# A change to a kernel

A Trainium2 kernel in raw Bass for eight cores. Each change is traced through the code before it is run; then its result is given, and at the end why.

## The inputs

From the reference program:

~~~python
kernel_name = 'mk_xattn_seq_d2_seqx_r8_bd6df9'
~~~

The reference program's inputs, by name, type and shape, before any split over the cores:

~~~text
x: float32 [4, 256, 256]
ctx_2048: float32 [4, 512, 256]
L0_xattn_w_q: float32 [256, 256]
L0_xattn_w_k: float32 [256, 256]
L0_xattn_w_v: float32 [256, 256]
L0_xattn_w_o: float32 [256, 256]
L0_xattn_alpha: float32 []
L1_xattn_ln1_scale: float32 [256]
L1_xattn_ln1_offset: float32 [256]
L1_xattn_wq1: float32 [256, 2048]
L1_xattn_bq1: float32 [2048]
L1_xattn_wk1: float32 [256, 2048]
L1_xattn_bk1: float32 [2048]
L1_xattn_wv1: float32 [256, 2048]
L1_xattn_bv1: float32 [2048]
L1_xattn_wo1: float32 [2048, 256]
L1_xattn_bo1: float32 [256]
L1_xattn_bias_k1: float32 [1, 1, 16, 128]
L1_xattn_bias_v1: float32 [1, 1, 16, 128]
L1_xattn_ln2_scale: float32 [256]
L1_xattn_ln2_offset: float32 [256]
L1_xattn_wq2: float32 [256, 2048]
L1_xattn_bq2: float32 [2048]
L1_xattn_wk2: float32 [256, 2048]
L1_xattn_bk2: float32 [2048]
L1_xattn_wv2: float32 [256, 2048]
L1_xattn_bv2: float32 [2048]
L1_xattn_wo2: float32 [2048, 256]
L1_xattn_bo2: float32 [256]
L1_xattn_bias_k2: float32 [1, 1, 16, 128]
L1_xattn_bias_v2: float32 [1, 1, 16, 128]
L1_xattn_ln_mlp_scale: float32 [256]
L1_xattn_ln_mlp_offset: float32 [256]
L1_xattn_w_fc1: float32 [256, 1024]
L1_xattn_b_fc1: float32 [1024]
L1_xattn_w_fc2: float32 [1024, 256]
L1_xattn_b_fc2: float32 [256]
~~~

## The kernel

This version passes the check below. Parts that the changes do not touch are left out, as marked.

~~~python
from contextlib import ExitStack
import numpy as np
import concourse.bass as bass
import concourse.mybir as mybir
from concourse.bass_utils import run_bass_kernel_spmd
F32 = mybir.dt.float32
F32R = mybir.dt.float32r
ALU = mybir.AluOpType
ACT = mybir.ActivationFunctionType
AX_X = mybir.AxisListType.X
P = 128
CORES = 8
B, LQ, D = 4, 256, 256
T = 512
HEADS, DH = 16, 128
F = 1024
LAYERS = 2
QN = B * LQ // CORES
DC, TC, FC = D // P, T // P, F // P
PAIRS = HEADS // 2
PW = 2 * DH
EPS = 1e-5
SCALE0 = float(D) ** -0.5
SCALE = float(DH) ** -0.5
HI, LO = 0, 1
PASSES = ((HI, LO), (HI, HI), (LO, HI))
WK, WQ, WV, WO = range(4)
PART = 2 * PW
HALF = 2 * PART
UP_BLOCK = 1 + LAYERS * PAIRS
DOWN_BLOCK = UP_BLOCK + 1
BLOCKS = DOWN_BLOCK + 1
SLOTS = (5, 4)
AHEAD = (5, 2)
RAW_SLOTS = 3
ROW_SLOTS = 3
LO_PIECES = 4
KEY_PAIRS = (5, 6)
S0, S1, G, Q, C, X = range(6)
KEY_BANKS = ((S1, S0, G, C, S1, X, G, C, X, G), (Q, G, Q, S0, S1, G, C, S0, G, C, X, G))
OUT_KEYS, RSTD_KEYS, LN_KEYS = ((), (3,)), ((1,), (4,)), ((2,), (5,))
ROW_KEYS, QUERY_KEYS, LATE_KEYS, SHIFT_KEYS = ((3,), (6, 7)), ((4,), ()), ((5,), (8,)), ((6, 7), (9,))
FIRST_PAIRS = 3
KEYS_BEHIND_LN = (5, 4)
STEPS = PAIRS + 1
LAST = LAYERS * PAIRS
START_FILL, QUERY_FILL, G_FILL, KEY_FILL = 11, 4, 4, (2, 0, 2, 2, 0, 5, 0, 5)
UP_CHUNKS, UP_W = 4, F // 4
BV, BIAS_V = 0, HEADS
LAYER_COLS = 2 * HEADS
LN_AT = LAYERS * LAYER_COLS
ALPHA_AT = LN_AT + 3 * 2 * DC
VECS = ALPHA_AT + 1
def first_pair(l):
    return 1 + l * PAIRS
def layer_of(n):
    return (n - 1) // PAIRS, (n - 1) % PAIRS
def heads_before(n):
    return 2 * n - 1 if n else 0
def has_keys(n):
    return n > 0 and layer_of(n)[1] < KEY_PAIRS[layer_of(n)[0]]
def keys_before(l):
    return 2 * sum(KEY_PAIRS[:l])
def gs_through(n):
    return sum(not has_keys(m) for m in range(n + 1))
def build_program():
    nc = bass.Bass("TRN2", target_bir_lowering=False)
    def dram(name, shape, kind="ExternalInput"):
        return nc.dram_tensor(name, shape, F32, kind=kind).ap()
# ... lines 70 to 77 left out
    key_row_dram = dram("key_rows", [LAYERS * PAIRS, 2 * PW])
    key_shift_dram = dram("key_shift_rows", [LAYERS * PAIRS, PW], "Internal")
# ... lines 80 to 82 left out
    with ExitStack() as ctx:
        def sb(name, shape, dt=F32):
            return ctx.enter_context(nc.sbuf_tensor(name, shape, dt))
        def ps(name, shape):
            return ctx.enter_context(nc.psum_tensor(name, shape, F32))
        def sem(name):
            return ctx.enter_context(nc.semaphore(name))
# ... lines 90 to 95 left out
        def columns(bank):
            return bank.rearrange("p a h q -> p (a h q)")
# ... lines 98 to 106 left out
        cS = sb("c_parts", [P, 2, TC, D], F32R)
# ... lines 108 to 116 left out
        def pair_columns(parts):
            return parts.rearrange("p s (a h q) -> p s a h q", a=2, h=2)
        last_cmS, last_mixS = pair_columns(kS[:, 1, :, 0]), kS[:, 1, :, 1, 0:PW].rearrange("p s (h q) -> p s h q", h=2)
        geluS = kS[:, 0].rearrange("p s h (f q) -> p s (h f) q", q=QN)
        raw = [sb(f"raw_{s}", [P, RAW_SLOTS, HALF]) for s in ("kq", "vo")]
        cT_raw, c_raw = sb("cT_raw", [P, DC * T]), sb("c_raw", [P, TC * D])
        xT_raw = sb("xT_raw", [P, DC * QN])
        x = sb("x", [QN, D])
        vecs, stage_bias = sb("vecs_sb", [P, VECS]), sb("stage_bias", [P, D])
        pair_rows = sb("pair_rows_sb", [P, ROW_SLOTS, 2, PW])
        key_rows, key_shift = sb("key_rows_sb", [LAYERS * PAIRS, 2 * PW]), sb("key_shift", [LAYERS * PAIRS, PW])
        q_rows, bias_products = sb("q_rows", [QN, PW]), sb("bias_products", [QN, PW])
        probs = cT_raw[:].rearrange("q (h t) -> q h t", h=2)
        xn = result = xT_raw
        spread, mix_sum, v_add = (c_raw[:, i * 2 * QN:(i + 1) * 2 * QN].rearrange("p (a q) -> p a q", a=2) for i in range(3))
        last_v_add = cT_raw[:, 0:PW].rearrange("p (h q) -> p h q", h=2)
        last_x_ps = scores_ps[:, 0].rearrange("p (h s q) -> p h s q", h=2, s=2)
        def cm_parts(n):
            return last_cmS if n == LAST else cmS
        def mix_parts(n):
            return last_mixS if n == LAST else mixS
        def v_add_of(n):
            return last_v_add if n == LAST else v_add
        def x_of(n):
            return last_x_ps if n == LAST else x_ps
# ... lines 142 to 152 left out
        d_xT, d_wq, d_x, d_c, d_vecs, d_rows, d_up_bias, d_out = (sem(f"d_{s}") for s in ("xT", "wq", "x", "c", "vecs", "rows", "up_bias", "out"))
        d_cT, d_key_rows, d_key_shift = sem("d_cT"), sem("d_key_rows"), sem("d_key_shift")
        d_raw = [[sem(f"d_raw_{s}{i}") for i in range(RAW_SLOTS)] for s in ("kq", "vo")]
        d_pair_rows = [sem(f"d_pair_rows{i}") for i in range(ROW_SLOTS)]
        consts_ready, c_in_lo, vo0_lo, vd_ready, key_shift_ready, products_ready, spread_ready, rstd_ready, pool_chain = (
            sem(s) for s in ("consts_ready", "c_in_lo", "vo0_lo", "vd_ready", "key_shift_ready", "products_ready", "spread_ready", "rstd_ready", "pool_chain"))
        w_hi, w_lo = [sem(f"w_{s}_hi") for s in ("kq", "vo")], [sem(f"w_{s}_lo") for s in ("kq", "vo")]
        in_hi, cT_hi, c_in_hi, vo0_hi, vo_hi, first_keys_hi, first_half_ready, first_mix_hi, q_hi, g_hi, k_hi, exp_done, eb_done, t_hi, c_hi, v_add_done, x_hi, gelu_done, gelu_hi = (
            sem(s) for s in ("in_hi", "cT_hi", "c_in_hi", "vo0_hi", "vo_hi", "first_keys_hi", "first_half_ready", "first_mix_hi", "q_hi", "g_hi", "k_hi", "exp_done", "eb_done", "t_hi", "c_hi", "v_add_done", "x_hi", "gelu_done", "gelu_hi"))
        chain, in_lo, cT_lo, vo_lo, first_keys_lo, first_sum_ready, first_mix_lo, q_rows_ready, q_lo, g_lo, k_lo, lb_ready, shift_ready, probs_ready, rz_ready, t_lo, c_lo, first_term_ready, mix_ready, x_lo, x_added, stage_bias_used = (
            sem(s) for s in ("dve_chain", "in_lo", "cT_lo", "vo_lo", "first_keys_lo", "first_sum_ready", "first_mix_lo", "q_rows_ready", "q_lo", "g_lo", "k_lo", "lb_ready", "shift_ready", "probs_ready", "rz_ready",
                             "t_lo", "c_lo", "first_term_ready", "mix_ready", "x_lo", "x_added", "stage_bias_used"))
        warm_ready, var_ready, xn_ready, h_hi, h_full_ready, h_lo, gelu_hi_dve, gelu_lo, result_ready = (
            sem(s) for s in ("warm_ready", "var_ready", "xn_ready", "h_hi", "h_full_ready", "h_lo", "gelu_hi_dve", "gelu_lo", "result_ready"))
        q_done, qT_done, vo_done, first_mix_done, g_done, k_done, s_done, t_done, bc_done, c_done, x_done, o_done, lnT_done, up_done, geluT_done, down_done = (
            sem(s) for s in ("q_done", "qT_done", "vo_done", "first_mix_done", "g_done", "k_done", "s_done", "t_done", "bc_done", "c_done", "x_done", "o_done",
                             "lnT_done", "up_done", "geluT_done", "down_done"))
        IN_XT, IN_WQ, IN_WK = range(3)
        def w_part(n, s, which):
            at = (which % 2) * PART
            return wS[which // 2][:, n % SLOTS[which // 2], s, at:at + PART].rearrange("p (a w) -> p a w", a=2)
        def first_part(s, which):
            return wS[which // 2][:, 0, s, (which % 2) * PART:(which % 2 + 1) * PART]
        def raw_first(which):
            return raw[which // 2][:, 0, (which % 2) * PART:(which % 2 + 1) * PART]
        def vec(l, which, head):
            at = l * LAYER_COLS + which + head
            return vecs[:, at:at + 1]
        def ln_vec(k, which, c):
            at = LN_AT + (2 * k + which) * DC + c
            return vecs[:, at:at + 1]
        def key_head(l, k):
            return keys_before(l) + k, k // 2, k % 2, KEY_BANKS[l][k]
        block = ctx.enter_context(nc.Block())
        @block.sync
        def _(sp):
            def load_half(n, half):
                if n >= RAW_SLOTS:
                    if n == RAW_SLOTS:
                        sp.wait_ge(in_lo, IN_WK + 1) if half == 0 else sp.wait_ge(vo0_lo, 2)
                    else:
                        sp.wait_ge(w_lo[half], n - RAW_SLOTS)
                    if half == 0 and RAW_SLOTS < n <= RAW_SLOTS + FIRST_PAIRS:
                        sp.wait_ge(first_keys_lo, n - RAW_SLOTS)
                sp.dma_start(raw[half][:, n % RAW_SLOTS], w_dram[n, half]).then_inc(d_raw[half][n % RAW_SLOTS], 16)
            def load_rows(n):
                if n > ROW_SLOTS:
                    sp.wait_ge(q_rows_ready, n - ROW_SLOTS)
                    sp.wait_ge(products_ready, n - ROW_SLOTS)
                elif n == 1:
                    sp.wait_ge(d_key_shift, 16)
                sp.dma_start(pair_rows[:, n % ROW_SLOTS, 0], pair_row_dram[n - 1].partition_broadcast(P)).then_inc(d_pair_rows[n % ROW_SLOTS], 16)
                sp.dma_start(pair_rows[:, n % ROW_SLOTS, 1], key_shift_dram[n - 1].partition_broadcast(P)).then_inc(d_pair_rows[n % ROW_SLOTS], 16)
            def load_stage_bias(k):
                if k:
                    sp.wait_ge(stage_bias_used, 1) if k == 1 else sp.wait_ge(x_added, first_pair(1))
                sp.dma_start(stage_bias[:], row_dram[k].partition_broadcast(P)).then_inc(d_rows, 16)
            sp.dma_start(xT_raw[:], xT_dram).then_inc(d_xT, 16)
            sp.dma_start(raw_first(WQ), first_dram[WQ]).then_inc(d_wq, 16)
            sp.dma_start(raw_first(WK), first_dram[WK]).then_inc(d_raw[0][0], 16)
            sp.dma_start(cT_raw[:], cT_dram).then_inc(d_cT, 16)
            load_half(0, 1)
            load_half(1, 0)
            sp.dma_start(c_raw[:], c_dram).then_inc(d_c, 16)
            load_half(2, 0)
            load_half(3, 0)
            sp.dma_start(key_rows[:], key_row_dram).then_inc(d_key_rows, 16)
            sp.dma_start(x[:], x_dram).then_inc(d_x, 16)
            sp.dma_start(vecs[:], vec_dram).then_inc(d_vecs, 16)
            load_half(4, 0)
            sp.wait_ge(key_shift_ready, 1)
            sp.dma_start(key_shift_dram, key_shift[:]).then_inc(d_key_shift, 16)
            load_half(5, 0)
            load_rows(1)
            load_rows(2)
            load_half(1, 1)
            load_stage_bias(0)
            load_rows(3)
            load_half(2, 1)
            for n in range(1, UP_BLOCK):
                if n + AHEAD[0] < BLOCKS:
                    load_half(n + AHEAD[0], 0)
                load_half(n + AHEAD[1], 1)
# ... lines 236 to 239 left out
                if n == UP_BLOCK - 3:
                    sp.wait_ge(q_rows_ready, UP_BLOCK - 1)
                    sp.wait_ge(products_ready, UP_BLOCK - 1)
                    sp.dma_start(up_bias, up_bias_dram[0].partition_broadcast(P)).then_inc(d_up_bias, 16)
            sp.wait_ge(result_ready, 1)
            sp.dma_start(out_dram, result[:]).then_inc(d_out, 16)
            sp.wait_ge(d_out, 16)
        @block.gpsimd
        def _(pool):
            links = [0]
            def link(ins):
                links[0] += 1
                ins.then_inc(pool_chain, 1)
                pool.wait_ge(pool_chain, links[0])
            link(nc.gpsimd.memset(ident[:], 0.0))
            nc.gpsimd.affine_select(out=ident[:], in_=ident[:], compare_op=ALU.not_equal, fill=1.0, base=0,
                                    pattern=[[-1, P]], channel_multiplier=1)
            nc.gpsimd.memset(minus_half[:], -0.5)
            nc.gpsimd.memset(ones[:], 1.0).then_inc(consts_ready, 1)
            pool.wait_ge(consts_ready, 1)
            def split_lo(n, half, first=0):
                pool.wait_ge(w_hi[half], n)
                s = n % SLOTS[half]
                for piece in range(first, LO_PIECES):
                    at = slice(piece * HALF // LO_PIECES, (piece + 1) * HALF // LO_PIECES)
                    ins = nc.gpsimd.tensor_tensor(wS[half][:, s, LO, at], raw[half][:, n % RAW_SLOTS, at], wS[half][:, s, HI, at].bitcast(F32),
                                                  ALU.subtract)
                ins.then_inc(w_lo[half], 1)
            def ln_rstd(k):
                pool.wait_ge(var_ready, k + 1)
                nc.gpsimd.tensor_tensor(rstd[:], var[:], minus_half[:], ALU.pow).then_inc(rstd_ready, 1)
                pool.wait_ge(xn_ready, k + 1)
            def bias_products_of(n):
                if n > 1:
                    pool.wait_ge(lb_ready, n - 1)
                pool.wait_ge(q_rows_ready, n)
                nc.gpsimd.tensor_tensor(bias_products[:], q_rows[:], pair_rows[:, n % ROW_SLOTS, 1], ALU.mult).then_inc(products_ready, 1)
            def spread_weights(n):
                pool.wait_ge(rz_ready, n)
                pool.wait_ge(bc_done, n - 1) if n > 1 else pool.wait_ge(c_in_lo, 2)
                for h in range(2):
                    ins = nc.gpsimd.tensor_scalar(spread[:, h], ones[:], eb[:, n % 2, h:h + 1], rz[:, n % 2, h:h + 1], ALU.mult, ALU.mult)
                ins.then_inc(spread_ready, 1)
            for i in range(2):
                at = slice(i * TC // 2, (i + 1) * TC // 2)
                pool.wait_ge(c_in_hi, 1)
                nc.gpsimd.tensor_tensor(cS[:, LO, at], c_raw[:].rearrange("p (c d) -> p c d", d=D)[:, at], cS[:, HI, at].bitcast(F32),
                                        ALU.subtract).then_inc(c_in_lo, 1)
            pool.wait_ge(d_key_rows, 16)
            nc.gpsimd.tensor_tensor(key_shift[:], key_rows[:, PW:2 * PW], key_rows[:, 0:PW], ALU.subtract).then_inc(key_shift_ready, 1)
            for n in range(1, FIRST_PAIRS + 1):
                split_lo(n, 0, LO_PIECES // 2)
            pool.wait_ge(d_vecs, 16)
            for l in range(LAYERS):
                at = l * LAYER_COLS
                ins = nc.gpsimd.tensor_tensor(vd[:, l], vecs[:, at + BIAS_V:at + BIAS_V + HEADS], vecs[:, at + BV:at + BV + HEADS], ALU.subtract)
            ins.then_inc(vd_ready, 1)
            ln_rstd(0)
            split_lo(4, 0)
            for l in range(LAYERS):
                n0 = first_pair(l)
                if l == 0:
                    split_lo(n0 - 1 + AHEAD[0], 0)
                    bias_products_of(n0)
                    bias_products_of(n0 + 1)
                    split_lo(1, 1)
                    split_lo(n0 - 1 + AHEAD[1], 1)
                else:
                    split_lo(n0 - 1 + AHEAD[0], 0)
                    bias_products_of(n0)
                    if KEY_PAIRS[l] > AHEAD[0]:
                        split_lo(n0 + AHEAD[0], 0)
                    split_lo(n0 - 1 + AHEAD[1], 1)
# ... lines 313 to 328 left out
        def _(act):
            act.wait_ge(consts_ready, 1)
            nc.scalar.activation(warm[:], ones[:, 0:1], ACT.Exp)
            def input_hi(hi, src, arrived):
                act.wait_ge(arrived, 16)
                nc.scalar.activation(hi, src, ACT.Copy).then_inc(in_hi, 1)
            def w0_hi(which):
                input_hi(first_part(HI, which), raw_first(which), d_wq if which == WQ else d_raw[which // 2][0])
            def split_hi(n, half):
                act.wait_ge(d_raw[half][n % RAW_SLOTS], 16 * (n // RAW_SLOTS + 1))
                if n >= SLOTS[half]:
                    if half == 0:
                        used = n - SLOTS[0]
                        if has_keys(used):
                            act.wait_ge(q_done, used + 1)
                        else:
                            act.wait_ge(s_done, heads_before(used + 1))
                    else:
                        act.wait_ge(o_done, n - SLOTS[1] + 1)
                nc.scalar.activation(wS[half][:, n % SLOTS[half], HI], raw[half][:, n % RAW_SLOTS], ACT.Copy).then_inc(w_hi[half], 1)
            def queries_hi(n):
                if n:
                    if n > 1:
                        act.wait_ge(s_done, heads_before(n - 1))
                    act.wait_ge(qT_done, n)
                else:
                    act.wait_ge(q_done, 1)
                nc.scalar.activation(qS[:, n % 2, HI], qT_ps, ACT.Copy).then_inc(q_hi, 1)
            def g_parts_hi(n):
                if n:
                    act.wait_ge(s_done, heads_before(n))
                act.wait_ge(g_done, gs_through(n))
                heads = slice(0, 2 if n else 1)
                nc.scalar.activation(gS[:, HI, :, heads], g_ps[:, :, heads], ACT.Copy).then_inc(g_hi, 1)
            def keys_hi(l, k):
                number, i, h, bank = key_head(l, k)
                act.wait_ge(k_done, number + 1)
                nc.scalar.activation(kS[:, i, HI, h], key_ps[bank], ACT.Copy).then_inc(k_hi, 1)
            def exps(n, h):
                if n:
                    act.wait_ge(t_done, 2 * n)
                act.wait_ge(shift_ready, heads_before(n) + h + 1)
                nc.scalar.activation(probs[:, h], scores_ps[:, h], ACT.Exp, bias=shift[:, n % 2, h:h + 1],
                                     scale=SCALE if n else SCALE0, accum_out=z[:, n % 2, h:h + 1]).then_inc(exp_done, 1)
            def bias_exps(n):
                for h in range(2):
                    nc.scalar.activation(eb[:, n % 2, h:h + 1], lb[:, n % 2, h:h + 1], ACT.Exp, bias=shift[:, n % 2, h:h + 1],
                                         scale=SCALE).then_inc(eb_done, 1)
            def probsT_hi(n):
                for j in range(2):
                    if n and j == 0:
                        act.wait_ge(c_done, n - 1) if n > 1 else act.wait_ge(o_done, 1)
                    act.wait_ge(t_done, 2 * n + j + 1)
                    chunks = slice(2 * j, 2 * j + 2)
                    heads = slice(0, 2 if n else 1)
                    nc.scalar.activation(probsT[:, HI, chunks, heads], pT_ps[:, chunks, heads], ACT.Copy).then_inc(t_hi, 1)
            def value_biases(n):
                l, i = layer_of(n)
                if 1 < n < LAST:
                    act.wait_ge(mix_ready, n - 1)
                act.wait_ge(bc_done, n)
                for h in range(2):
                    ins = nc.scalar.activation(v_add_of(n)[:, h], bcast_ps[:, h], ACT.Identity, bias=vec(l, BV, 2 * i + h),
                                               scale=vd[:, l, 2 * i + h:2 * i + h + 1])
                ins.then_inc(v_add_done, 1)
            def cmix_hi(n):
                if 1 < n < LAST:
                    act.wait_ge(x_done, n - 1)
                act.wait_ge(c_done, n)
                nc.scalar.activation(cm_parts(n)[:, HI], cmix_ps[:], ACT.Copy).then_inc(c_hi, 1)
            def mix_hi(n):
                if n < LAST:
                    act.wait_ge(o_done, n)
                act.wait_ge(first_term_ready, n)
                nc.scalar.activation(mix_parts(n)[:, HI], mix_sum, ACT.Copy).then_inc(x_hi, 1)
            def normalized_hi(k):
                act.wait_ge(lnT_done, k + 1)
                for c in range(DC):
                    if c:
                        act.wait_ge(h_full_ready, 2 * k + 1)
                    nc.scalar.activation(hT[:, HI, c], lnT_ps[c], ACT.Identity, bias=ln_vec(k, 1, c), scale=ln_vec(k, 0, c)).then_inc(h_hi, 1)
            def first_keys_parts_hi():
                act.wait_ge(d_raw[0][1], 16)
                for which, ready in ((WK, first_keys_hi), (WQ, w_hi[0])):
                    at = slice(which * PART, (which + 1) * PART)
                    nc.scalar.activation(wS[0][:, 1, HI, at], raw[0][:, 1, at], ACT.Copy).then_inc(ready, 1)
            def first_mix_parts_hi():
                act.wait_ge(first_mix_done, 1)
                nc.scalar.activation(last_v_add, x_ps[:, :, 1], ACT.Copy).then_inc(first_half_ready, 1)
                act.wait_ge(first_sum_ready, 1)
                nc.scalar.activation(first_mixS[:, HI], x_ps[:, :, 0], ACT.Copy).then_inc(first_mix_hi, 1)
            input_hi(xT[:, HI].rearrange("p c q -> p (c q)"), xT_raw[:], d_xT)
# ... lines 421 to 432 left out
            act.wait_ge(vo_done, 1)
            nc.scalar.activation(voS[:, HI], vo_ps, ACT.Copy).then_inc(vo_hi, 1)
            probsT_hi(0)
            split_hi(2, 0)
            keys_hi(0, 0)
            split_hi(3, 0)
            first_mix_parts_hi()
            keys_hi(0, 1)
            keys_hi(0, 2)
            split_hi(4, 0)
            keys_hi(0, 3)
            normalized_hi(0)
            keys_hi(0, 4)
            split_hi(5, 0)
            act.wait_ge(vd_ready, 1)
            for l in range(LAYERS):
                n0 = first_pair(l)
                if KEY_PAIRS[l] > AHEAD[0]:
                    split_hi(n0 + AHEAD[0], 0)
                queries_hi(n0)
                for k in (KEYS_BEHIND_LN[l], KEYS_BEHIND_LN[l] - 1):
# ... lines 454 to 519 left out
            def gelu(i):
                act.wait_ge(up_done, i + 1)
                nc.scalar.activation(gelu_full[:, i * UP_W:(i + 1) * UP_W], up_ps[i], ACT.Gelu).then_inc(gelu_done, 1)
            def geluT_hi(i):
                act.wait_ge(geluT_done, i + 1)
                nc.scalar.activation(geluS[:, HI, 2 * i:2 * i + 2], geluT_ps[i], ACT.Copy).then_inc(gelu_hi, 1)
# ... lines 526 to 533 left out
        def _(dve):
            links = [0]
            max_marks = {}
            def mark(ins):
                links[0] += 1
                ins.then_inc(chain, 1)
                return links[0]
            def link(ins):
                dve.wait_ge(chain, mark(ins))
            def input_lo(k, lo, src, hi):
                dve.wait_ge(in_hi, k + 1)
                nc.vector.tensor_tensor(lo, src, hi.bitcast(F32), ALU.subtract).then_inc(in_lo, 1)
            def w0_lo(k, which):
                input_lo(k, first_part(LO, which), raw_first(which), first_part(HI, which))
            def query_rows(n):
                dve.wait_ge(d_pair_rows[n % ROW_SLOTS], 32 * ((n - 1) // ROW_SLOTS + 1 if n % ROW_SLOTS else n // ROW_SLOTS))
                if n > 1:
                    dve.wait_ge(qT_done, n - 1)
                    dve.wait_ge(products_ready, n - 1)
                dve.wait_ge(q_done, n + 1)
                nc.vector.tensor_tensor(q_rows[:], q_ps, pair_rows[:, n % ROW_SLOTS, 0], ALU.add).then_inc(q_rows_ready, 1)
            def bias_logits(n):
                dve.wait_ge(products_ready, n)
                nc.vector.reduce_sum(lb[:, n % 2], bias_products[:].rearrange("q (h d) -> q h d", h=2), AX_X).then_inc(lb_ready, 1)
            def queries_lo(n):
                dve.wait_ge(q_hi, n + 1)
                nc.vector.tensor_tensor(qS[:, n % 2, LO], qT_ps, qS[:, n % 2, HI].bitcast(F32), ALU.subtract).then_inc(q_lo, 1)
            def g_parts_lo(n):
                dve.wait_ge(g_hi, gs_through(n))
                heads = slice(0, 2 if n else 1)
                nc.vector.tensor_tensor(gS[:, LO, :, heads], g_ps[:, :, heads], gS[:, HI, :, heads].bitcast(F32), ALU.subtract).then_inc(g_lo, 1)
            def keys_lo(l, k):
                number, i, h, bank = key_head(l, k)
                dve.wait_ge(k_hi, number + 1)
                nc.vector.tensor_tensor(kS[:, i, LO, h], key_ps[bank], kS[:, i, HI, h].bitcast(F32), ALU.subtract).then_inc(k_lo, 1)
            def maximum(n, h):
                dve.wait_ge(s_done, heads_before(n) + h + 1)
                max_marks[n, h] = mark(nc.vector.reduce_max(mx[:, n % 2, h:h + 1], scores_ps[:, h], AX_X))
            def shift_of(n, h):
                s = n % 2
                if n:
                    dve.wait_ge(lb_ready, n)
                dve.wait_ge(chain, max_marks[n, h])
                if n:
                    ins = nc.vector.tensor_scalar(shift[:, s, h:h + 1], mx[:, s, h:h + 1], lb[:, s, h:h + 1], -SCALE, ALU.max, ALU.mult)
                else:
                    ins = nc.vector.tensor_scalar(shift[:, 0, 0:1], mx[:, 0, 0:1], -SCALE0, None, ALU.mult)
                ins.then_inc(shift_ready, 1)
# ... lines 582 to 594 left out
            def probsT_lo(n, j):
                dve.wait_ge(t_hi, 2 * n + j + 1)
                chunks = slice(2 * j, 2 * j + 2)
                heads = slice(0, 2 if n else 1)
                nc.vector.tensor_tensor(probsT[:, LO, chunks, heads], pT_ps[:, chunks, heads],
                                        probsT[:, HI, chunks, heads].bitcast(F32), ALU.subtract).then_inc(t_lo, 1)
            def cmix_lo(n):
                dve.wait_ge(c_hi, n)
                nc.vector.tensor_tensor(cm_parts(n)[:, LO], cmix_ps[:], cm_parts(n)[:, HI].bitcast(F32), ALU.subtract).then_inc(c_lo, 1)
            def mix_first(n):
                dve.wait_ge(v_add_done, n)
                dve.wait_ge(x_done, n)
                nc.vector.tensor_tensor(mix_sum, x_of(n)[:, :, 0], v_add_of(n), ALU.add).then_inc(first_term_ready, 1)
            def mix_second(n):
                dve.wait_ge(first_term_ready, n)
                nc.vector.tensor_tensor(x_of(n)[:, :, 1], x_of(n)[:, :, 1], mix_sum, ALU.add).then_inc(mix_ready, 1)
            def mix_lo(n):
                dve.wait_ge(mix_ready, n)
                dve.wait_ge(x_hi, n)
                nc.vector.tensor_tensor(mix_parts(n)[:, LO], x_of(n)[:, :, 1], mix_parts(n)[:, HI].bitcast(F32), ALU.subtract).then_inc(x_lo, 1)
            def add_out(n):
                dve.wait_ge(x_added, min(n, LAST - 1))
                dve.wait_ge(o_done, n + 1)
                nc.vector.tensor_tensor(x[:], out_ps, x[:], ALU.add).then_inc(x_added, 1)
            def layer_norm(k):
                def keys_meanwhile(which):
                    if k < LAYERS:
                        for i in which[k]:
                            keys_lo(k, i)
# ... lines 624 to 632 left out
                dve.wait_ge(rstd_ready, k + 1)
                nc.vector.tensor_scalar(xn[:], rows, mv[:, 0:1], rstd[:], ALU.subtract, ALU.mult).then_inc(xn_ready, 1)
                keys_meanwhile(LN_KEYS)
                dve.wait_ge(lnT_done, k + 1)
# ... lines 637 to 641 left out
                dve.wait_ge(h_hi, 2 * k + 2)
                nc.vector.tensor_tensor(hT[:, LO], h_full, hT[:, HI].bitcast(F32), ALU.subtract).then_inc(h_lo, 1)
            def add_stage_bias(k):
                dve.wait_ge(d_rows, 16 * (k + 1))
                if k:
                    nc.vector.tensor_tensor(x[:], out_ps, stage_bias[:], ALU.add).then_inc(x_added, 1)
                else:
                    nc.vector.tensor_tensor(x[:], x[:], stage_bias[:], ALU.add).then_inc(stage_bias_used, 1)
                    dve.wait_ge(stage_bias_used, 1)
            def first_keys_parts_lo(n):
                dve.wait_ge(first_keys_hi, 1) if n == 1 else dve.wait_ge(w_hi[0], n)
                s = n % SLOTS[0]
                nc.vector.tensor_tensor(wS[0][:, s, LO, 0:PART], raw[0][:, n % RAW_SLOTS, 0:PART], wS[0][:, s, HI, 0:PART].bitcast(F32),
                                        ALU.subtract).then_inc(first_keys_lo, 1)
            def first_mix_sum():
                dve.wait_ge(first_half_ready, 1)
                nc.vector.tensor_tensor(x_ps[:, :, 0], x_ps[:, :, 0], last_v_add, ALU.add).then_inc(first_sum_ready, 1)
            def first_mix_parts_lo():
                dve.wait_ge(first_mix_hi, 1)
                nc.vector.tensor_tensor(first_mixS[:, LO], x_ps[:, :, 0], first_mixS[:, HI].bitcast(F32), ALU.subtract).then_inc(first_mix_lo, 1)
            nc.vector.memset(probsT[:, HI, 0:2].rearrange("p c h q -> p (c h q)").bitcast(F32), 1.0).then_inc(warm_ready, 1)
            input_lo(IN_XT, xT[:, LO].rearrange("p c q -> p (c q)"), xT_raw[:], xT[:, HI].rearrange("p c q -> p (c q)"))
# ... lines 664 to 666 left out
            for c in range(DC):
                dve.wait_ge(cT_hi, c + 1)
                nc.vector.tensor_tensor(cT[:, LO, c], cT_raw[:, c * T:(c + 1) * T], cT[:, HI, c].bitcast(F32), ALU.subtract).then_inc(cT_lo, 1)
            g_parts_lo(0)
            for i, which in enumerate((WV, WO)):
                dve.wait_ge(vo0_hi, i + 1)
                nc.vector.tensor_tensor(first_part(LO, which), raw_first(which), first_part(HI, which).bitcast(F32), ALU.subtract).then_inc(vo0_lo, 1)
            maximum(0, 0)
            shift_of(0, 0)
            first_keys_parts_lo(1)
            dve.wait_ge(d_c, 16)
            nc.vector.tensor_copy(cS[:, HI].rearrange("p c d -> p (c d)"), c_raw[:]).then_inc(c_in_hi, 1)
            dve.wait_ge(vo_hi, 1)
            nc.vector.tensor_tensor(voS[:, LO], vo_ps, voS[:, HI].bitcast(F32), ALU.subtract).then_inc(vo_lo, 1)
            for j in range(2):
                probsT_lo(0, j)
            first_keys_parts_lo(2)
            keys_lo(0, 0)
            first_mix_sum()
            dve.wait_ge(d_vecs, 16)
            dve.wait_ge(exp_done, 1)
            link(nc.vector.reciprocal(rz0[:], z[:, 0, 0:1]))
            link(nc.vector.tensor_scalar(rz0[:], rz0[:], vecs[:, ALPHA_AT:ALPHA_AT + 1], None, ALU.mult))
            first_mix_parts_lo()
            first_keys_parts_lo(3)
            dve.wait_ge(d_x, 16)
            dve.wait_ge(o_done, 1)
            nc.vector.scalar_tensor_tensor(x[:], out_ps, rz0[:], x[:], ALU.mult, ALU.add).then_inc(x_added, 1)
            layer_norm(0)
            for l in range(LAYERS):
                n0 = first_pair(l)
                for k in ROW_KEYS[l]:
                    keys_lo(l, k)
                query_rows(n0)
                for k in QUERY_KEYS[l]:
                    keys_lo(l, k)
                queries_lo(n0)
                for k in LATE_KEYS[l]:
                    keys_lo(l, k)
                bias_logits(n0)
                for h in range(2):
                    maximum(n0, h)
                for h in range(2):
                    shift_of(n0, h)
                query_rows(n0 + 1)
                add_stage_bias(l)
# ... lines 713 to 776 left out
            def geluT_lo(i):
                at = slice(2 * i, 2 * i + 2)
                nc.vector.tensor_tensor(geluS[:, LO, at], geluT_ps[i], geluS[:, HI, at].bitcast(F32), ALU.subtract).then_inc(gelu_lo, 1)
# ... lines 780 to 793 left out
        def _(pe):
            def product(out, terms, late=None, lo_ready=None, begun=False, open_end=False):
                passes = [(term, parts) for term in terms for parts in PASSES]
                if late is not None:
                    passes.sort(key=lambda one: one[1][late])
                for i, ((lhsT, rhs), parts) in enumerate(passes):
                    if late is not None and parts[late] == LO and passes[i - 1][1][late] == HI:
                        lo_ready()
                    ins = nc.tensor.matmul(out, lhsT(parts[0]), rhs(parts[1]), start=(i == 0 and not begun), stop=(i == len(passes) - 1 and not open_end))
                return ins
            def first_queries():
                pe.wait_ge(in_lo, IN_XT + 1)
                pe.wait_ge(in_hi, IN_WQ + 1)
                for h in range(2):
                    ins = product(qT_ps[:, h], [(lambda s, c=c: w_part(0, s, WQ)[:, c, h * DH:(h + 1) * DH], lambda s, c=c: xT[:, s, c])
                                                for c in range(DC)], late=0, lo_ready=lambda: pe.wait_ge(in_lo, IN_WQ + 1))
                ins.then_inc(q_done, 1)
            def queries(n):
                l, i = layer_of(n)
                pe.wait_ge(w_lo[0], n)
                pe.wait_ge(q_lo, n)
                if i == 0:
                    if Q in KEY_BANKS[l]:
                        wait_bank_keys(l, Q)
                    pe.wait_ge(h_hi, 2 * l + 2)
                product(q_ps, [(lambda s, c=c: hT[:, s, c], lambda s, c=c: w_part(n, s, WQ)[:, c]) for c in range(DC)],
                        late=0, lo_ready=lambda: pe.wait_ge(h_lo, l + 1)).then_inc(q_done, 1)
            def query_transposes(n):
                pe.wait_ge(q_rows_ready, n)
                for h in range(2):
                    ins = nc.tensor.transpose(qT_ps[:, h], q_rows[:, h * DH:(h + 1) * DH], ident[:])
                ins.then_inc(qT_done, 1)
# ... lines 826 to 844 left out
            def wait_bank_keys(l, bank):
                pe.wait_ge(k_lo, keys_before(l) + max(k for k in range(2 * KEY_PAIRS[l]) if KEY_BANKS[l][k] == bank) + 1)
            def q_times_k(n):
# ... lines 848 to 855 left out
                else:
                    pe.wait_ge(in_lo, IN_WK + 1)
                    pe.wait_ge(q_hi, 1)
                    for j in range(DC):
                        ins = product(g_ps[:, j, 0], [(lambda s, h=h: w_part(0, s, WK)[:, h, j * P:(j + 1) * P], lambda s, h=h: qS[:, 0, s, h])
                                                      for h in range(2)], late=1, lo_ready=lambda: pe.wait_ge(q_lo, 1))
                ins.then_inc(g_done, 1)
            def scores(n, heads=(0, 1)):
                l, i = layer_of(n)
                for h in heads:
# ... lines 866 to 869 left out
                    else:
                        pe.wait_ge(cT_lo, DC)
                    if has_keys(n):
                        pe.wait_ge(k_lo, keys_before(l) + 2 * i + 2)
                        pe.wait_ge(q_hi, n + 1)
                        ins = product(scores_ps[:, h], [(lambda s: qS[:, n % 2, s, h], lambda s: kS[:, i, s, h])],
                                      late=0, lo_ready=lambda: pe.wait_ge(q_lo, n + 1))
                    else:
                        pe.wait_ge(g_hi, gs_through(n))
                        ins = product(scores_ps[:, h], [(lambda s, j=j: gS[:, s, j, h], lambda s, j=j: cT[:, s, j]) for j in range(DC)],
                                      late=0, lo_ready=lambda: pe.wait_ge(g_lo, gs_through(n)))
                    ins.then_inc(s_done, 1)
            def transposes(n):
                if n == 0:
                    pe.wait_ge(consts_ready, 1)
                else:
                    pe.wait_ge(t_lo, 2 * n)
                    pe.wait_ge(v_add_done, n - 1)
                heads = 2 if n else 1
                for c in range(TC):
                    if n and c == TC // 2:
                        pe.wait_ge(x_added, n - 1 if layer_of(n)[1] else n)
                    for h in range(heads):
                        if c == 0:
                            pe.wait_ge(probs_ready, 2 * n - 1 + h) if n else pe.wait_ge(exp_done, 1)
                        ins = nc.tensor.transpose(pT_ps[:, c, h], probs[:, h, c * P:(c + 1) * P], ident[:])
                    if c % 2:
                        ins.then_inc(t_done, 1)
            def spread_transposes(n):
                pe.wait_ge(t_lo, 2 * n + 1)
                pe.wait_ge(spread_ready, n)
                for h in range(2):
                    ins = nc.tensor.transpose(bcast_ps[:, h], spread[:, h], ident[:])
                ins.then_inc(bc_done, 1)
            def mix_context(n, between=None):
                if n == 1:
                    pe.wait_ge(c_in_lo, 2)
                if layer_of(n)[1] == 0:
                    wait_bank_keys(layer_of(n)[0], C)
                if n > 1:
                    pe.wait_ge(c_lo, n - 1)
                for j in range(DC):
                    if between and j:
                        between()
                    for part, ready, context_parts in ((HI, t_hi, (LO, HI)), (LO, t_lo, (HI,))):
                        for c in range(TC):
                            if j == 0 and c % 2 == 0:
                                pe.wait_ge(ready, 2 * n + 1 + c // 2)
                            for s in context_parts:
                                ins = nc.tensor.matmul(cmix_ps[:, j], cS[:, s, c, j * P:(j + 1) * P], probsT[:, part, c],
                                                       start=(c == 0 and (part, s) == (HI, LO)), stop=(c == TC - 1 and part == LO))
                ins.then_inc(c_done, 1)
            def two_terms(out, terms):
                for i, (lhsT, rhs) in enumerate(terms):
                    wide = (out, lhsT(HI), rhs(slice(0, 2)))
                    narrow = (out[:, 0], lhsT(LO), rhs(HI))
                    for lhs in ((wide, narrow) if i == 0 else (narrow, wide)):
                        ins = nc.tensor.matmul(*lhs, start=(i == 0 and lhs is wide), stop=(i == len(terms) - 1 and lhs is wide))
                return ins
            def head_outputs(n):
# ... lines 930 to 932 left out
                elif n > 1:
                    pe.wait_ge(x_lo, n - 1)
                if layer_of(n)[1] == 0:
                    wait_bank_keys(layer_of(n)[0], X)
                pe.wait_ge(c_lo, n)
                for h in range(2):
                    ins = two_terms(x_of(n)[:, h], [(lambda s, c=c: w_part(n, s, WV)[:, c, h * DH:(h + 1) * DH], lambda s, c=c: cm_parts(n)[:, s, c, h])
                                                 for c in range(DC)])
                ins.then_inc(x_done, 1)
            def residual(n):
                pe.wait_ge(x_added, min(n, LAST - 1))
                pe.wait_ge(t_lo, 2 * n + 2 if n < LAST - 1 else 2 * LAST + 2)
                nc.tensor.matmul(out_ps, ident[:], x[:], start=True, stop=False)
            def attention_out(n):
                if n in (first_pair(1) - 1, LAST - 1):
                    residual(n)
                pe.wait_ge(w_lo[1], n)
                pe.wait_ge(x_added, min(n, LAST - 1))
                pe.wait_ge(t_lo, 2 * n + 2 if layer_of(n)[1] == PAIRS - 1 else 2 * n + 4)
                pe.wait_ge(x_hi, n)
                product(out_ps, [(lambda s, h=h: mix_parts(n)[:, s, h], lambda s, h=h: w_part(n, s, WO)[:, h]) for h in range(2)],
                        late=0, lo_ready=lambda: pe.wait_ge(x_lo, n), begun=n in (first_pair(1) - 1, LAST - 1, LAST), open_end=n == LAST - 1).then_inc(o_done, 1)
            def output_weights():
                pe.wait_ge(vo0_lo, 2)
                for j in range(DC):
                    ins = product(vo_ps[:, j], [(lambda s, a=a: w_part(0, s, WV)[:, a, j * P:(j + 1) * P], lambda s, a=a: w_part(0, s, WO)[:, a])
                                                for a in range(2)])
                ins.then_inc(vo_done, 1)
            def first_mix():
                pe.wait_ge(c_in_hi, 1)
                for context_part in (HI, LO):
                    for c in range(TC):
                        if c % 2 == 0:
                            pe.wait_ge(t_lo if context_part == HI else c_in_lo, c // 2 + 1)
                        for j in range(DC):
                            context = cS[:, context_part, c, j * P:(j + 1) * P]
                            if context_part == HI:
                                nc.tensor.matmul(x_ps[:, j], context, probsT[:, 0:2, c, 0], start=(j == 0 and c == 0), stop=False)
                            else:
                                ins = nc.tensor.matmul(x_ps[:, j, 0], context, probsT[:, HI, c, 0], start=False, stop=(j == DC - 1 and c == TC - 1))
                ins.then_inc(first_mix_done, 1)
            def first_out():
                pe.wait_ge(vo_lo, 1)
                pe.wait_ge(first_mix_hi, 1)
                product(out_ps, [(lambda s, c=c: first_mixS[:, s, c], lambda s, c=c: voS[:, s, c]) for c in range(DC)],
                        late=0, lo_ready=lambda: pe.wait_ge(first_mix_lo, 1)).then_inc(o_done, 1)
            def ln_transposes(k):
                pe.wait_ge(xn_ready, k + 1)
                for c in range(DC):
                    ins = nc.tensor.transpose(lnT_ps[c], xn[:, c * P:(c + 1) * P], ident[:])
                ins.then_inc(lnT_done, 1)
            def up_biases():
                pe.wait_ge(d_up_bias, 16)
                pe.wait_ge(c_lo, UP_BLOCK - 1)
                for i in range(UP_CHUNKS):
                    nc.tensor.matmul(up_ps[i], ident[:], up_bias[:, i * UP_W:(i + 1) * UP_W], start=True, stop=False)
            def keep_clock(count, operand, bank):
                for i in range(count):
                    nc.tensor.matmul(key_ps[bank], operand[:, 0:P], operand, start=True, stop=True)
            def next_keys(l, k):
                if l + 1 < LAYERS:
                    keys(l + 1, k)
                else:
                    keep_clock(KEY_FILL[k], cT[:, HI, 0], Q)
# ... lines 997 to 1072 left out
            def up_w(s, c, i):
                half, at = divmod(c * F + i * UP_W, HALF)
                return wS[half][:, UP_BLOCK % SLOTS[half], s, at:at + UP_W]
            def down_w(s, f):
                half, at = divmod(f * D, HALF)
                return wS[half][:, DOWN_BLOCK % SLOTS[half], s, at:at + D]
            def up(i):
                product(up_ps[i], [(lambda s, c=c: hT[:, s, c], lambda s, c=c: up_w(s, c, i)) for c in range(DC)],
                        late=0, lo_ready=lambda: pe.wait_ge(h_lo, LAYERS + 1), begun=True).then_inc(up_done, 1)
            def gelu_transposes(i):
                pe.wait_ge(gelu_done, i + 1)
                for f in range(2):
                    at = (2 * i + f) * P
                    ins = nc.tensor.transpose(geluT_ps[i][:, f], gelu_full[:, at:at + P], ident[:])
                ins.then_inc(geluT_done, 1)
# ... lines 1088 to 1118 left out
def by_rows(a):
    return a.reshape(-1, P, a.shape[-1]).transpose(1, 0, 2).reshape(P, -1)
def weight_blocks(inputs):
    wq, wk, wv, wo = (inputs[f"L0_xattn_w_{s}"] for s in "qkvo")
    blocks = [np.concatenate([by_rows(wk), by_rows(wq.T), by_rows(wv), by_rows(wo.T)], 1)]
    for l in range(LAYERS):
        wq, wk, wv, wo = (inputs[f"L1_xattn_w{s}{l + 1}"] for s in "qkvo")
        for i in range(PAIRS):
            cols = slice(i * PW, (i + 1) * PW)
            keys = by_rows(wk[:, cols]) if i < KEY_PAIRS[l] else by_rows(wk[:, cols].T)
            blocks.append(np.concatenate([keys, by_rows(wq[:, cols]), by_rows(wv[:, cols]), by_rows(wo[cols])], 1))
    blocks += [by_rows(inputs["L1_xattn_w_fc1"]), by_rows(inputs["L1_xattn_w_fc2"])]
    return blocks[0], np.ascontiguousarray(np.stack(blocks).reshape(BLOCKS, P, 2, HALF).transpose(0, 2, 1, 3))
def vector_columns(inputs):
    cols = []
    for l in range(LAYERS):
        cols += [inputs[f"L1_xattn_{s}{l + 1}"].reshape(HEADS, DH).T for s in ("bv", "bias_v")]
    for ln in ("ln1", "ln2", "ln_mlp"):
        cols += [inputs[f"L1_xattn_{ln}_{s}"].reshape(DC, P).T for s in ("scale", "offset")]
    cols.append(np.repeat(inputs["L0_xattn_alpha"].reshape(1, 1), P, 0))
    return np.ascontiguousarray(np.concatenate(cols, 1))
# ... lines 1140 to 1142 left out
    query_rows, key_rows = (np.concatenate([np.concatenate([inputs[f"L1_xattn_{s}{l + 1}"].reshape(PAIRS, PW) for s in names], 1)
                                            for l in range(LAYERS)]) for names in (("bq",), ("bk", "bias_k")))
# ... lines 1145 to 1148 left out
    for core in range(CORES):
# ... lines 1150 to 1155 left out
~~~

## The check

Each version is built for the chip and then run in the instruction-level simulator with its race detector on. The run must end, and the outputs must be finite and agree with the reference within bounds. A version can fail by a data race, a semaphore race, a deadlock, NaN or inf, wrong values, a read of memory that it has not written, or a refusal by the build. The simulator fills memory that was never written with NaN and refuses most reads of bytes that still belong to an earlier tile.

## Change 1, to the kernel above

~~~diff
--- before.py
+++ after.py
@@ -39,8 +39,8 @@
 S0, S1, G, Q, C, X = range(6)
 KEY_BANKS = ((S1, S0, G, C, S1, X, G, C, X, G), (Q, G, Q, S0, S1, G, C, S0, G, C, X, G))
 OUT_KEYS, RSTD_KEYS, LN_KEYS = ((), (3,)), ((1,), (4,)), ((2,), (5,))
-ROW_KEYS, QUERY_KEYS, LATE_KEYS, SHIFT_KEYS = ((3,), (6, 7)), ((4,), ()), ((5,), (8,)), ((6, 7), (9,))
-FIRST_PAIRS = 3
+ROW_KEYS, QUERY_KEYS, LATE_KEYS, SHIFT_KEYS = ((3,), (6, 7)), ((), ()), ((4, 5), (8,)), ((6, 7), (9,))
+FIRST_PAIRS = 4
 KEYS_BEHIND_LN = (5, 4)
 STEPS = PAIRS + 1
 LAST = LAYERS * PAIRS
@@ -126,6 +126,7 @@
         pair_rows = sb("pair_rows_sb", [P, ROW_SLOTS, 2, PW])
         key_rows, key_shift = sb("key_rows_sb", [LAYERS * PAIRS, 2 * PW]), sb("key_shift", [LAYERS * PAIRS, PW])
         q_rows, bias_products = sb("q_rows", [QN, PW]), sb("bias_products", [QN, PW])
+        c_rows = c_raw[:].rearrange("p (c d) -> p c d", d=D)
         probs = cT_raw[:].rearrange("q (h t) -> q h t", h=2)
         xn = result = xT_raw
         spread, mix_sum, v_add = (c_raw[:, i * 2 * QN:(i + 1) * 2 * QN].rearrange("p (a q) -> p a q", a=2) for i in range(3))
@@ -159,8 +160,8 @@
         w_hi, w_lo = [sem(f"w_{s}_hi") for s in ("kq", "vo")], [sem(f"w_{s}_lo") for s in ("kq", "vo")]
         in_hi, cT_hi, c_in_hi, vo0_hi, vo_hi, first_keys_hi, first_half_ready, first_mix_hi, q_hi, g_hi, k_hi, exp_done, eb_done, t_hi, c_hi, v_add_done, x_hi, gelu_done, gelu_hi = (
             sem(s) for s in ("in_hi", "cT_hi", "c_in_hi", "vo0_hi", "vo_hi", "first_keys_hi", "first_half_ready", "first_mix_hi", "q_hi", "g_hi", "k_hi", "exp_done", "eb_done", "t_hi", "c_hi", "v_add_done", "x_hi", "gelu_done", "gelu_hi"))
-        chain, in_lo, cT_lo, vo_lo, first_keys_lo, first_sum_ready, first_mix_lo, q_rows_ready, q_lo, g_lo, k_lo, lb_ready, shift_ready, probs_ready, rz_ready, t_lo, c_lo, first_term_ready, mix_ready, x_lo, x_added, stage_bias_used = (
-            sem(s) for s in ("dve_chain", "in_lo", "cT_lo", "vo_lo", "first_keys_lo", "first_sum_ready", "first_mix_lo", "q_rows_ready", "q_lo", "g_lo", "k_lo", "lb_ready", "shift_ready", "probs_ready", "rz_ready",
+        chain, in_lo, cT_lo, vo_lo, c_in_lo_dve, first_keys_lo, first_sum_ready, first_mix_lo, q_rows_ready, q_lo, g_lo, k_lo, lb_ready, shift_ready, probs_ready, rz_ready, t_lo, c_lo, first_term_ready, mix_ready, x_lo, x_added, stage_bias_used = (
+            sem(s) for s in ("dve_chain", "in_lo", "cT_lo", "vo_lo", "c_in_lo_dve", "first_keys_lo", "first_sum_ready", "first_mix_lo", "q_rows_ready", "q_lo", "g_lo", "k_lo", "lb_ready", "shift_ready", "probs_ready", "rz_ready",
                              "t_lo", "c_lo", "first_term_ready", "mix_ready", "x_lo", "x_added", "stage_bias_used"))
         warm_ready, var_ready, xn_ready, h_hi, h_full_ready, h_lo, gelu_hi_dve, gelu_lo, result_ready = (
             sem(s) for s in ("warm_ready", "var_ready", "xn_ready", "h_hi", "h_full_ready", "h_lo", "gelu_hi_dve", "gelu_lo", "result_ready"))
@@ -212,18 +213,18 @@
             sp.dma_start(raw_first(WK), first_dram[WK]).then_inc(d_raw[0][0], 16)
             sp.dma_start(cT_raw[:], cT_dram).then_inc(d_cT, 16)
             load_half(0, 1)
+            sp.dma_start(key_rows[:], key_row_dram).then_inc(d_key_rows, 16)
             load_half(1, 0)
             sp.dma_start(c_raw[:], c_dram).then_inc(d_c, 16)
             load_half(2, 0)
             load_half(3, 0)
-            sp.dma_start(key_rows[:], key_row_dram).then_inc(d_key_rows, 16)
+            sp.wait_ge(key_shift_ready, 1)
+            sp.dma_start(key_shift_dram, key_shift[:]).then_inc(d_key_shift, 16)
             sp.dma_start(x[:], x_dram).then_inc(d_x, 16)
             sp.dma_start(vecs[:], vec_dram).then_inc(d_vecs, 16)
+            load_rows(1)
             load_half(4, 0)
-            sp.wait_ge(key_shift_ready, 1)
-            sp.dma_start(key_shift_dram, key_shift[:]).then_inc(d_key_shift, 16)
             load_half(5, 0)
-            load_rows(1)
             load_rows(2)
             load_half(1, 1)
             load_stage_bias(0)
@@ -276,18 +277,15 @@
                 nc.gpsimd.tensor_tensor(bias_products[:], q_rows[:], pair_rows[:, n % ROW_SLOTS, 1], ALU.mult).then_inc(products_ready, 1)
             def spread_weights(n):
                 pool.wait_ge(rz_ready, n)
-                pool.wait_ge(bc_done, n - 1) if n > 1 else pool.wait_ge(c_in_lo, 2)
+                pool.wait_ge(bc_done, n - 1) if n > 1 else pool.wait_ge(c_in_lo_dve, 1)
                 for h in range(2):
                     ins = nc.gpsimd.tensor_scalar(spread[:, h], ones[:], eb[:, n % 2, h:h + 1], rz[:, n % 2, h:h + 1], ALU.mult, ALU.mult)
                 ins.then_inc(spread_ready, 1)
-            for i in range(2):
-                at = slice(i * TC // 2, (i + 1) * TC // 2)
-                pool.wait_ge(c_in_hi, 1)
-                nc.gpsimd.tensor_tensor(cS[:, LO, at], c_raw[:].rearrange("p (c d) -> p c d", d=D)[:, at], cS[:, HI, at].bitcast(F32),
-                                        ALU.subtract).then_inc(c_in_lo, 1)
             pool.wait_ge(d_key_rows, 16)
             nc.gpsimd.tensor_tensor(key_shift[:], key_rows[:, PW:2 * PW], key_rows[:, 0:PW], ALU.subtract).then_inc(key_shift_ready, 1)
-            for n in range(1, FIRST_PAIRS + 1):
+            pool.wait_ge(c_in_hi, 1)
+            nc.gpsimd.tensor_tensor(cS[:, LO, 0:TC // 2], c_rows[:, 0:TC // 2], cS[:, HI, 0:TC // 2].bitcast(F32), ALU.subtract).then_inc(c_in_lo, 1)
+            for n in range(1, 4):
                 split_lo(n, 0, LO_PIECES // 2)
             pool.wait_ge(d_vecs, 16)
             for l in range(LAYERS):
@@ -295,12 +293,12 @@
                 ins = nc.gpsimd.tensor_tensor(vd[:, l], vecs[:, at + BIAS_V:at + BIAS_V + HEADS], vecs[:, at + BV:at + BV + HEADS], ALU.subtract)
             ins.then_inc(vd_ready, 1)
             ln_rstd(0)
-            split_lo(4, 0)
+            split_lo(4, 0, LO_PIECES // 2)
             for l in range(LAYERS):
                 n0 = first_pair(l)
                 if l == 0:
+                    bias_products_of(n0)
                     split_lo(n0 - 1 + AHEAD[0], 0)
-                    bias_products_of(n0)
                     bias_products_of(n0 + 1)
                     split_lo(1, 1)
                     split_lo(n0 - 1 + AHEAD[1], 1)
@@ -439,9 +437,9 @@
             first_mix_parts_hi()
             keys_hi(0, 1)
             keys_hi(0, 2)
+            normalized_hi(0)
+            keys_hi(0, 3)
             split_hi(4, 0)
-            keys_hi(0, 3)
-            normalized_hi(0)
             keys_hi(0, 4)
             split_hi(5, 0)
             act.wait_ge(vd_ready, 1)
@@ -680,6 +678,8 @@
             nc.vector.tensor_tensor(voS[:, LO], vo_ps, voS[:, HI].bitcast(F32), ALU.subtract).then_inc(vo_lo, 1)
             for j in range(2):
                 probsT_lo(0, j)
+            dve.wait_ge(c_in_hi, 1)
+            nc.vector.tensor_tensor(cS[:, LO, TC // 2:TC], c_rows[:, TC // 2:TC], cS[:, HI, TC // 2:TC].bitcast(F32), ALU.subtract).then_inc(c_in_lo_dve, 1)
             first_keys_parts_lo(2)
             keys_lo(0, 0)
             first_mix_sum()
@@ -700,6 +700,8 @@
                 query_rows(n0)
                 for k in QUERY_KEYS[l]:
                     keys_lo(l, k)
+                if l == 0:
+                    first_keys_parts_lo(4)
                 queries_lo(n0)
                 for k in LATE_KEYS[l]:
                     keys_lo(l, k)
@@ -902,8 +904,6 @@
                     ins = nc.tensor.transpose(bcast_ps[:, h], spread[:, h], ident[:])
                 ins.then_inc(bc_done, 1)
             def mix_context(n, between=None):
-                if n == 1:
-                    pe.wait_ge(c_in_lo, 2)
                 if layer_of(n)[1] == 0:
                     wait_bank_keys(layer_of(n)[0], C)
                 if n > 1:
@@ -963,7 +963,7 @@
                 for context_part in (HI, LO):
                     for c in range(TC):
                         if c % 2 == 0:
-                            pe.wait_ge(t_lo if context_part == HI else c_in_lo, c // 2 + 1)
+                            pe.wait_ge(t_lo, c // 2 + 1) if context_part == HI else pe.wait_ge((c_in_lo, c_in_lo_dve)[c // 2], 1)
                         for j in range(DC):
                             context = cS[:, context_part, c, j * P:(j + 1) * P]
                             if context_part == HI:
~~~

### Trace

1. The hunks, in order.
 - Constants: `QUERY_KEYS` becomes `((), ())`, `LATE_KEYS` becomes `((4, 5), (8,))`, `FIRST_PAIRS` goes from 3 to 4.
 - `c_rows` is a view of `c_raw`. Semaphore `c_in_lo_dve` is added.
 - SP: `key_rows`, the `key_shift` store and `load_rows(1)` move earlier.
 - Pool: `spread_weights(1)` waits on `c_in_lo_dve`. The key shift comes first, only chunks 0-1 of `cS` LO remain, `split_lo(4)` starts at piece 2, and `bias_products_of(1)` precedes `split_lo(5)`.
 - ACT: `normalized_hi(0)` and `keys_hi(0, 3)` precede `split_hi(4, 0)`.
 - DVE: gains chunks 2-3 of `cS` LO and `first_keys_parts_lo(4)`.
 - PE: `mix_context` loses its `c_in_lo` wait; `first_mix` takes two semaphores.

2. Key order. DVE layer 0 handles 0, then 1 (RSTD), 2 (LN), 3 (ROW), 4 and 5 (LATE), 6 and 7 (SHIFT), then 8 and 9. The `k_lo` numbers still rise in key order, so a count of k+1 still means key k. Layer 1 is unaltered.

3. Does key 4 now wait in a circle? It follows `queries_lo(1)`, which needs `q_hi` 2, hence `qT_done` 1, hence `q_rows_ready` 1. That increment comes from `query_rows(1)`, ahead of key 4. `keys_hi(0, 4)` precedes `queries_hi(1)` on ACT and needs only `k_done` 5. Key 4 sits in S1, the last layer-0 key there; S1 is next needed by `scores(1)`, whose maxima follow key 4 on DVE. Key 5 was already behind `queries_lo`. The PE sequence is partly left out (sums of steps, `keys`), but no printed line asks for `k_lo` 5 before the query transposes.

4. `c_rows` and the split. `c_raw` is [128, 1024], so `c_rows` is [128, 4, 256]. Pool writes chunks 0:2, DVE chunks 2:4; both operand shapes are [128, 2, 256], all SBUF, subtract into F32R as before. Together they cover 0..3 once. DVE reads HI that it has just written, and the automatic DRAIN after each DVE op does not make such a read safe by the Trainium skill's VectorE page. The added `dve.wait_ge(c_in_hi, 1)` supplies the completion wait. Pool also waits for `c_in_hi` 1.

5. `first_mix`: in the LO pass c=0 waits `c_in_lo` 1 and c=2 waits `c_in_lo_dve` 1, with `(c_in_lo, c_in_lo_dve)[c // 2]` indexing 0 and 1. Each has exactly one increment. The removed PE wait in `mix_context(1)` asked for both halves; PE has already passed both waits in `first_mix`, since `first_mix_done` leads to `first_out`, `x_added` and pair 1. Nothing printed still waits for `c_in_lo` 2.

6. Can a reuse of `c_raw` hit a reader? `spread` covers columns 0:256, `mix_sum` 256:512, `v_add` 512:768. Pool read 0:512 and DVE 512:1024. `spread_weights(1)` waits `rz_ready` 1, and the dropped wait covered Pool's own read. That read's `c_in_lo` is awaited by PE before `first_mix_done`, which passes through ACT, `o_done` 1 and the layer norm to pair 1's scores and `rz_ready` 1. So Pool's read is complete. `v_add` by ACT follows `bc_done` 1, after `spread_ready` 1, after `c_in_lo_dve` 1. `mix_sum` follows `v_add_done` 1. Each reuse has a chain.

7. SP order. `load_half(3,0)` needs `in_lo` 3. `key_shift_ready` now comes from Pool's first real operation, which needs only `d_key_rows`, issued before. `load_rows(1)` waits `d_key_shift` 16 before reading the DRAM rows, and `load_rows(2)` follows on SP. `load_half(4,0)` needs `w_lo[0]` 1 and `first_keys_lo` 1. Pool reaches `split_lo(1)` after `c_in_hi`, whose `c_raw` load was issued earlier. DVE reaches that copy without any later SP load. `load_half(5,0)` needs counts 2 and 2, from blocks already loaded. The x and vecs loads sit behind only the key shift wait, so DVE gets them.

8. Block 4's LO. HALF is 1024 and PART 512; Pool's pieces 2 and 3 cover 512:1024, DVE covers 0:512, slot 4%5=4, raw slot 4%3=1. DVE waits `w_hi[0]` 4: increments are block 1, then `split_hi` 2, 3, 4, so 4 names block 4. Raw slot 1 is refilled by `load_half(7, 0)`, which waits `w_lo[0]` 4 and, since 3 < 7 <= 7, `first_keys_lo` 4. Middle trip: `load_half(6,0)` waits 3 and 3. `load_half(8,0)` waits only `w_lo[0]` 5, which suffices for block 5, split wholly by Pool.

9. Does a reader of block 4's WK wait for the DVE half? Key 6 (i=3) reads it. `keys` is left out, so its use of `FIRST_PAIRS` is not visible; no verdict is built on it.

10. Could `first_keys_parts_lo(4)` stand too late? It follows `query_rows(1)`, which needs `q_done` 2. A PE key 6 ahead of `queries(1)` would form a circle. Keys 6 and 7 are SHIFT_KEYS, after `shift_of` or near it, and ACT's printed keys before `queries_hi(1)` end at 4. The PE schedule is left out; printed lines show no such order.

11. ACT order. `normalized_hi(0)` needs `lnT_done` 1 and, for c=1, `h_full_ready` 1. DVE needs keys 1 and 2 HI before that, both issued earlier, and key 3 only in ROW_KEYS, after the layer norm. `first_keys_parts_lo(3)` needs `w_hi[0]` 3, issued. Pool's `ln_rstd(0)` stands before `split_lo(4)`, so it never waits for `split_hi(4)`. No circle appears. Key 3's bank C held its data until after the layer norm in the old DVE order too, so the ACT swap reads the same live banks.

12. Pool order: `bias_products_of(1)` waits `q_rows_ready` 1, needing `queries(1)` on PE, with `w_lo[0]` 1 and h parts; none needs block 5's LO. `split_hi(5)` needs `s_done` 1. `split_lo(5)` then closes. `bias_logits(1)` waits `products_ready` 1, available earlier than before. The pair rows were awaited by DVE at 32 before `q_rows_ready`.

13. Weighing: the riskiest new access is DVE's LO write and raw read for block 4; `first_keys_lo` 4 in `load_half(7, 0)` guards the refill and `w_hi[0]` 4 guards the source. What remains is the hidden PE placement and wait of key 6. No printed line shows a fault; the forecast is a pass.

Verdict before the run: it passes the check (chance of passing: 82 in 100).

### Result

The version passed the check. It also gave the right result on a Trainium2 chip.

## Why change 1 passed

A near version failed with a data race:

~~~text
RaceCondition: Single-core race (core 0)
READ(c_parts) without proper synchronization with prior op WRITE(c_parts) which is DVE instruction #14, but this READ is only synchronized with DVE instructions through #12.
Prior Instruction I-1167 : DVE TensorCopy out=[dt.float32r@c_parts_set:[[2048, 128], [1, 1024]]] in=[dt.float32@c_raw_set:[[1024, 128], [1, 1024]]]  update:S[c_in_hi]++1
Current Instruction I-1174 : DVE TensorTensor out=[dt.float32r@c_parts_set+1536:[[2048, 128], [1, 512]]] in=[dt.float32@c_raw_set+512:[[1024, 128], [1, 512]], dt.float32@c_parts_set+512:[[2048, 128], [1, 512]]] op=AluOpType.subtract  update:S[c_in_lo_dve]++1
~~~

From that version to this one:

~~~diff
--- before.py
+++ after.py
@@ -679,4 +679,5 @@
             for j in range(2):
                 probsT_lo(0, j)
+            dve.wait_ge(c_in_hi, 1)
             nc.vector.tensor_tensor(cS[:, LO, TC // 2:TC], c_rows[:, TC // 2:TC], cS[:, HI, TC // 2:TC].bitcast(F32), ALU.subtract).then_inc(c_in_lo_dve, 1)
             first_keys_parts_lo(2)
~~~

The change moves the LO split of `cS` chunks 2 and 3 from Pool to DVE, the engine that also writes the HI parts with `tensor_copy`. The new subtract therefore reads bytes that an earlier DVE instruction wrote. In the kernel before the change Pool did this read behind `pool.wait_ge(c_in_hi, 1)`. Here the added `dve.wait_ge(c_in_hi, 1)` makes DVE wait for the copy's completion before the subtract.

The near version differs only by lacking that line. Its message names the pair: TensorCopy I-1167, DVE instruction #14, and TensorTensor I-1174, which reads `c_parts` from offset 512 and is synchronized only through #12. `first_keys_parts_lo(1)` and the copy come after `shift_of(0, 0)`. Number #12 is likely that shift, known through the exp, transpose and `t_hi` chain. None of those waits covers the copy.

The deciding rule, in line with the message and the Trainium skill's VectorE page: a DVE read after DVE's own write needs a wait that covers the write, or an explicit drain, between the two. The page also measured that one intervening DVE op removed the stale read. Three DVE subtracts stand between this pair, so harm on a chip from the near version is unclear; it was not run there.

The other half stays safe because Pool keeps its `c_in_hi` wait, and `first_mix` waits once on each LO semaphore.

The trace in hindsight. The forecast was right. Step 4 decided it: it named the DVE write then read, cited the drain rule and closed it with `dve.wait_ge(c_in_hi, 1)`. Step 13 ranked block 4's split as riskiest instead, although the near failure lies at step 4's read.

Step 7 is false in "The x and vecs loads sit behind only the key shift wait": `load_half(3, 0)` before them also waits `in_lo` 3. The finding stands, since that wait comes before those loads in the old order too.

Steps 3, 9, 10 and 12 leaned on left-out PE lines. The pass settles for the checker that key 6 reads block 4 in order and that the new key order makes no circle.

To carry over. When part of a job moves onto the engine that produces its input, check for a completion wait between that engine's own write and the new read, since the old cross-engine wait does not move with it by itself.
